# A change to a kernel

A Trainium2 kernel in raw Bass for eight cores. Each change is traced through the code before it is run; then its result is given, and at the end why.

## The inputs

From the reference program:

~~~python
kernel_name = 'mk_macaron_d1_jaxref_4096_70c49c'
~~~

The reference program's inputs, by name, type and shape, before any split over the cores:

~~~text
L0_attn_x: float32 [2, 4096, 4096]
L0_attn_Wq: float32 [4096, 4096]
L0_attn_Wk: float32 [128, 4096]
L0_attn_Wv: float32 [128, 4096]
L0_attn_Wo: float32 [4096, 4096]
L0_ffn_W_base: float32 [4096, 4096]
L0_ffn_b_base: float32 [4096]
L0_ffn_W_router: float32 [8, 4096]
L0_ffn_A: float32 [8, 16, 4096]
L0_ffn_B: float32 [8, 4096, 16]
~~~

## The kernel

This version passes the check below. Parts that the changes do not touch are left out, as marked.

~~~python
import numpy as np
import concourse.bass as bass
import concourse.mybir as mybir
from concourse.bass_utils import run_bass_kernel_spmd
from contextlib import ExitStack
F32 = mybir.dt.float32
BF16 = mybir.dt.bfloat16
AX = mybir.AxisListType
ALU = mybir.AluOpType
ACT = mybir.ActivationFunctionType
D = 4096
NC = 32
H = 32
DH = 128
OWN = 1024
EXT = 1536
NKC = EXT // 128
SCALE = 1.0 / float(np.sqrt(128.0))
EPS = 1e-5
AW = 56784
def resh(ap, shape):
    names = [chr(97 + i) for i in range(len(shape))]
    return ap.rearrange("p (" + " ".join(names) + ") -> p " + " ".join(names),
                        **{n: s for n, s in zip(names, shape)})
class Region:
    def __init__(self, t, off, words):
        self.t, self.off, self.end = t, off, off + words
    def f32(self, words, shape=None):
        o = self.off
        self.off += words
        assert self.off <= self.end, (self.off, self.end)
        ap = self.t[:, o:o + words]
        return resh(ap, shape) if shape else ap
    def bf16(self, n, shape=None):
        ap = self.f32((n + 1) // 2).bitcast(BF16)
        return resh(ap, shape) if shape else ap
    def sub(self, words):
        o = self.off
        self.off += words
        assert self.off <= self.end, (self.off, self.end)
        return Region(self.t, o, words)
    def again(self):
        return Region(self.t, self.off, self.end - self.off)
def program(T):
    nc = bass.Bass("TRN2", target_bir_lowering=False, dynamic_dma_scratch_size=2048)
    dt = lambda n, s, d=F32, k="ExternalInput": nc.dram_tensor(n, s, d, kind=k).ap()
# ... lines 47 to 66 left out
    E = ctx.enter_context
    arena = E(nc.sbuf_tensor("arena", [128, AW], F32))
    PS = E(nc.psum_tensor("PS", [128, 4096], F32))
    bank = lambda b: PS[:, b * 512:(b + 1) * 512]
    bankh = lambda b: PS[:, b * 512:(b + 1) * 512].bitcast(BF16)
    tk = lambda t: slice(t * 512, (t + 1) * 512)
    root = Region(arena, 0, AW)
    cst = root.sub(1488)
    XCR = [root.sub(8192) for _ in range(3)]
    OR = root.sub(16384)
    WR = [root.sub(2048) for _ in range(3)]
    SGR = root.sub(4096)
    KVR = root.sub(4096)
# ... lines 80 to 91 left out
    vmb = cst.bf16(NKC)
    a01 = cst.f32(16)
    eyef = cst.f32(128)
    rst = cst.f32(NC * 8)
# ... lines 96 to 128 left out
    sqr = o1.sub(1024)
    f1["sqs"] = [sqr.again().f32(1024)[:, k * 512:(k + 1) * 512] for k in range(2)]
    vTb = [sqr.bf16(512) for _ in range(2)]
    OT = OR.again().bf16(2 * H * 512, (2, H, 512))
    x1r = XCR[1].again()
    f2 = dict(ar=x1r.bf16(NC * 136, (NC, 136)), bb=x1r.bf16(D),
              xs=[x1r.f32(512) for _ in range(4)], tmp=[x1r.f32(512) for _ in range(2)],
              hw=x1r.bf16(OWN))
    kv2 = KVR.again()
    f2.update(acc1=kv2.f32(1024), acc2=kv2.f32(1024), sqs=[kv2.f32(512) for _ in range(2)],
              rh=kv2.f32(1024))
    FF = {"f1": f1, "wo": f2, "f2": f2}
    kvr = KVR.again()
    krb = kvr.bf16(EXT)
    vext = kvr.bf16(NKC * 130, (NKC, 130))
    tab = [[kvr.f32(512) for _ in range(2)] for _ in range(2)]
    tab = {0: tab[0], 1: tab[1], 2: tabh}
    att = XCR[2].again()
    sgb = [att.bf16(3072) for _ in range(2)]
    rt1 = [att.f32(512) for _ in range(2)]
    rt2 = [att.f32(512) for _ in range(2)]
    qrb = [att.bf16(512) for _ in range(2)]
    utm = [att.f32(128) for _ in range(4)]
    obf = [att.bf16(128) for _ in range(8)]
    usm = [att.f32(8) for _ in range(2)]
    x2v = XCR[2].again().f32(8192)
    xbuf = [KVR.again().f32(4096), x2v[:, 0:4096], x2v[:, 4096:8192], SGR.again().f32(4096)]
    up0 = XCR[0].again().f32(8192)
    x2s = [up0[:, 4096 + k * 1024:4096 + (k + 1) * 1024] for k in range(4)]
    x2s += [x2v[:, k * 1024:(k + 1) * 1024] for k in range(8)]
    upo = OR.again().f32(8192)
    x2s += [upo[:, k * 1024:(k + 1) * 1024] for k in range(8)]
    xc3 = [xc[0], xc[2]]
    NAMES = ["cst", "setup", "cast", "rcopy", "pcopy", "hwcopy", "acczero",
             "moments", "sqrt", "normed", "turned", "mturn", "dmul", "hwt", "evac", "acc",
             "mlow", "mrcol", "mhwt", "mk", "mout", "mstat",
             "sq", "meanback", "varback", "ln", "rs1", "tables", "kvhalf", "krope", "vmul", "vdone",
             "mkv", "mvt", "c1v", "c1p", "mq", "rope", "qadd", "msc", "sig", "mav", "comb", "mtr", "ocopy",
             "c2v", "c2p"]
    NAMES += ["stg%d" % k for k in range(2)] + ["xa%d" % k for k in range(4)] + ["xb%d" % k for k in range(4)]
    NAMES += ["xs%d" % k for k in range(4)] + ["st%d" % k for k in range(4)]
    NAMES += ["rg%d" % k for k in range(8)] + ["ry%d" % k for k in range(20)] + ["cs%d" % k for k in range(2)]
    S = {n: E(nc.semaphore("s_" + n)) for n in NAMES}
    C = {n: 0 for n in NAMES}
    def up(name, key, by=1):
        C[name] += by
        T[name, key] = C[name]
        return S[name], by
    def at(name, key):
        return S[name], T.get((name, key), 1)
    TK, TV, TQ, TO, TF = 32, 33, 34, 66, 98
    halves = [(0, 0), (0, 1), (1, 0), (1, 1), ("wa", 0), ("wa", 1), (2, 0), (2, 1), ("bs", 0), ("bs", 1)]
    halves += [(k, hf) for k in range(3, TO + 7) for hf in range(2)] + [("wa2", 0), ("wa2", 1)]
    halves += [(TO + 7, 0), (TO + 7, 1), ("bs2", 0), ("bs2", 1)]
    halves += [(k, hf) for k in range(TO + 8, TF + 32) for hf in range(2)]
    HALF = {key: m for m, key in enumerate(halves)}
    def half_src(key):
        k, hf = key
        cols = slice(hf * 2048, (hf + 1) * 2048)
        if k in ("wa", "wa2"):
            return wa_h[:, cols]
        if k in ("bs", "bs2"):
# ... lines 191 to 202 left out
    def half_dst(key):
        k, hf = key
        ch = slice(hf * 16, (hf + 1) * 16)
        if k == "wa":
            return f1["ar"][:, ch, 0:128]
        if k == "wa2":
            return f2["ar"][:, ch, 0:128]
        if k == "bs":
            return resh(f1["bb"], (NC, 128))[:, ch, :]
        if k == "bs2":
            return resh(f2["bb"], (NC, 128))[:, ch, :]
        return wring[k % 3][:, ch, :]
    order1 = [(of, t) for t in range(3) for of in range(3)]
# ... lines 216 to 222 left out
    EV = [("f1",) + p for p in order1] + [("wo",) + p for p in ordero] + [("f2",) + p for p in order2]
    EN = {key: n for n, key in enumerate(EV)}
    MM = [("f1",) + p for p in order1] + [("wo",) + p for p in ordero] + [("f2",) + p for p in prods2]
    MN = {key: n for n, key in enumerate(MM)}
    def bank_of(key):
        base = {"f1": 0, "wo": 96, "f2": 96}[key[0]]
        return (MN[key] - base) % 4
    def before_in_bank(key):
        n = MN[key] - 4
        return MM[n] if n >= 0 and (key[0] != "wo" or n >= 96) else None
    tile_last = {}
    for of in range(32):
        tile_last[of] = ("mk", ("f1", of, 2 if of < 29 else 1))
        tile_last[TO + of] = ("mout", ("wo", of, 1))
        tile_last[TF + of] = ("mk", ("f2", of, 1))
    tile_last[TK] = ("mkv", (1, 0))
    tile_last[TV] = ("mkv", (1, 1))
    for h in range(H):
        tile_last[TQ + h] = ("mq", 2 * h + 1)
    xslot = [0, 1, 2, 0, 1, 2, 0, 1, 2, 0, 3, 0]
    x1_seq = [(t, c) for t in (2, 0, 1) for c in range(0, NC, 2)]
    x1_slot = [n % 8 if n < 32 else n % 4 for n in range(48)]
    x1_after, nx = [], 8
    for n in range(48):
        x1_after.append([])
        while nx < 48 and nx - (8 if nx < 36 else 4) <= n:
            x1_after[n].append(nx)
            nx += 1
    x1_of = {}
    for n, (t, c) in enumerate(x1_seq):
        x1_of[(t, c)] = x1_of[(t, c + 1)] = n
    c1 = lambda n: "c1p" if n % 4 == 3 else "c1v"
    MB = {2: (6, 4), 0: (7, 5), 1: (6, 4)}
    x2_seq = [(t, c) for t in range(2) for c in range(0, NC, 2)]
    x2_slot = [n if n < 12 else 12 + (n - 12) % 8 for n in range(32)]
    x2_after, nx = [], 20
    for n in range(32):
        x2_after.append([])
        while nx < 32 and nx - 8 <= n:
            x2_after[n].append(nx)
            nx += 1
    x2_of = {}
    for n, (t, c) in enumerate(x2_seq):
        x2_of[(t, c)] = x2_of[(t, c + 1)] = n
    c2 = lambda n: "c2p" if n % 4 == 3 else "c2v"
    MB2 = {0: (6, 4), 1: (7, 5)}
    NU = 2 * H
    SC_AT = [13, 15, 18, 23, 26, 29]
    SB = [(2,), (3,), (4,), (5,), (0, 1), (6, 7)]
    AV_AT = {0: 0, 4: 1, 16: 2, 21: 3}
    kv_bank = {2: (0, 1), 0: (2, 3), 1: (4, 5)}
    def ext_slot(e):
        return 8 + e if e < 2 else (e - 2 if e < 10 else e)
    def s_col(j, p):
        if 2 <= j <= 5:
            return (j - 2) * 512 + p * 128
        if j < 2:
            return 2048 + j * 256 + p * 128
        return 2560 + (j - 6) * 256 + (p - 2) * 128
    def sc_bank(u, k):
        return 2 + (6 * u + k) % 3
    def sync(sy):
        sy.dma_start(out=eyef, in_=eye_h).then_inc(*up("cst", 0, 16))
        sy.dma_start(out=bh, in_=bb_h).then_inc(*up("cst", 1, 16))
        sy.dma_start(out=vmf, in_=vm_h).then_inc(*up("cst", 2, 16))
        sy.dma_start(out=a01, in_=a01_h).then_inc(*up("cst", 3, 16))
        sy.dma_start(out=rst, in_=wr_h).then_inc(*up("cst", 4, 16))
        def half(*key):
            m = HALF[key]
            if m >= 2:
                sy.wait_ge(*at("cast", m - 2))
            if m in (10, 11):
                sy.wait_ge(*at("normed", 10))
            sy.dma_start(out=stg[m % 2], in_=half_src(key)).then_inc(*up("stg%d" % (m % 2), m, 16))
        def tile(k):
            half(k, 0)
            half(k, 1)
        def piece(i):
            k = xslot[i]
            if i == 10:
                sy.wait_ge(*at("cast", HALF[("bs", 1)]))
            earlier = [j for j in range(i) if xslot[j] == k]
            if earlier:
                sy.wait_ge(*at("normed", earlier[-1]))
            sy.dma_start(out=xbuf[k][:, 0:2048], in_=xp_h[i][:, 0:2048]).then_inc(*up("xa%d" % k, i, 16))
            sy.dma_start(out=xbuf[k][:, 2048:4096], in_=xp_h[i][:, 2048:4096]).then_inc(*up("xb%d" % k, i, 16))
        def residual(n):
# ... lines 310 to 312 left out
            k = n % 4
            if stage == "wo" and n - 96 < 4:
                sy.wait_ge(*at("mq", NU - 1))
            elif n >= 4:
                sy.wait_ge(*at("st%d" % k, n - 4))
# ... lines 318 to 327 left out
        def x1_load(n):
# ... lines 329 to 336 left out
            if n < 8:
                sy.wait_ge(*at("hwcopy", ("f1", 2)))
                sy.wait_ge(*at("mturn", (10, 3)))
                sy.wait_ge(*at("normed", 11))
            sy.dma_start(out=resh(ring4[k], (2, 512)), in_=x1h[t, c:c + 2].rearrange("c p n -> p c n")
                         ).then_inc(*up("rg%d" % k, n, 16))
        def x1_loads_behind(first, count):
            for n in range(first, first + count):
                for m in x1_after[n]:
                    x1_load(m)
# ... lines 347 to 380 left out
        def residual1(n):
            if n < 96:
                residual(n)
# ... lines 384 to 399 left out
        def table(t, j, earlier):
            sy.wait_ge(*at("mk", ("f1", 31, 1)))
            if earlier is not None:
                sy.wait_ge(*at("tables", (earlier, 1)))
            sy.dma_start(out=csr[2 * j], in_=cos_h[t]).then_inc(*up("cs%d" % j, (t, 0), 16))
            sy.dma_start(out=csr[2 * j + 1], in_=sin_h[t]).then_inc(*up("cs%d" % j, (t, 1), 16))
# ... lines 406 to 420 left out
        def x2_load(n):
# ... lines 422 to 428 left out
            if n < 12:
                sy.wait_ge(*at("mtr", NU - 1))
                sy.wait_ge(*at("ocopy", NU - 1))
                sy.wait_ge(*at("comb", (NU - 1, 3)))
                sy.wait_ge(*at("qadd", NU - 1))
                sy.wait_ge(*at("mq", NU - 1))
            else:
                sy.wait_ge(*at("mout", ("wo", 31, 0)))
            sy.dma_start(out=resh(x2s[k], (2, 512)), in_=x2h[t, c:c + 2].rearrange("c p n -> p c n")
                         ).then_inc(*up("ry%d" % k, n, 16))
        def x2_loads_behind(first, count):
            for n in range(first, first + count):
                for m in x2_after[n]:
                    x2_load(m)
        def residualo(n):
            if n < 160:
                residual(n)
# ... lines 446 to 495 left out
        for of in range(3, 32):
            if of > 3 and of + 3 < 32:
                tile(TF + of + 3)
            for t in range(2):
# ... lines 500 to 504 left out
    def gpsimd(q):
# ... lines 506 to 508 left out
        def store(stage, of, t, sums=True):
            n = EN[stage, of, t]
            f = FF[stage]
            xs = f["xs"][n % 4]
            dst = {"f1": x1h, "wo": x2h, "f2": out_h}[stage]
            q.wait_ge(*at("evac", n))
            q.dma_start(out=dst[t, of], in_=xs).then_inc(*up("st%d" % (n % 4), n, 16))
            if sums:
                a1 = f["acc1"][:, tk(t)]
                a2 = f["acc2"][:, tk(t)]
                if (stage, t) in last_sum:
                    q.wait_ge(*at("acc", ("a2", last_sum[stage, t])))
                q.tensor_tensor(a1, a1, xs, ALU.add).then_inc(*up("acc", ("a1", n)))
                q.wait_ge(*at("sq", n))
                q.tensor_tensor(a2, a2, f["sqs"][n % 2], ALU.add).then_inc(*up("acc", ("a2", n)))
                last_sum[stage, t] = n
        for t in range(3):
# ... lines 526 to 530 left out
        def center1(first, count):
            for n in range(first, first + count):
                if n % 4 == 3:
                    t, c = x1_seq[n]
                    q.wait_ge(*at("rg%d" % x1_slot[n], n))
                    q.wait_ge(*at("meanback", ("f1", t)))
                    q.wait_ge(*at("mk", ("f1", 31, t)))
                    q.tensor_tensor(xc[t][:, c:c + 2, :], resh(ring4[x1_slot[n]], (2, 512)),
                                    f1["acc1"][:, tk(t)].unsqueeze(1).broadcast_to([128, 2, 512]),
                                    ALU.subtract).then_inc(*up("c1p", n))
        store("f1", 29, 2, False)
        store("f1", 30, 2, False)
        store("f1", 31, 2, False)
        center1(0, 2)
        store("f1", 29, 0, False)
        center1(2, 5)
        store("f1", 30, 0, False)
        center1(7, 5)
        store("f1", 31, 0, False)
        center1(12, 4)
        store("f1", 29, 1, False)
        center1(16, 5)
        store("f1", 30, 1, False)
        center1(21, 5)
        store("f1", 31, 1, False)
        center1(26, 22)
        for u in range(NU):
            q.wait_ge(*at("rope", u))
            if u >= 2:
                q.wait_ge(*at("sig", (u - 2, 5)))
            q.tensor_tensor(qrb[u % 2], rt1[u % 2], rt2[u % 2], ALU.add).then_inc(*up("qadd", u))
        q.wait_ge(*at("acczero", "wo"))
        q.drain()
        store("wo", 0, 0)
        store("wo", 0, 1)
        for of in range(1, 29):
            for t in range(2):
                store("wo", of, t)
        def center2(first, count):
            for n in range(first, first + count):
                if n % 4 == 3:
                    t, c = x2_seq[n]
                    q.wait_ge(*at("ry%d" % x2_slot[n], n))
                    q.wait_ge(*at("meanback", ("wo", t)))
                    if n >= 8:
                        q.wait_ge(*at("c2v", 2))
                        q.wait_ge(*at("c2p", 3))
                    if n >= 16:
                        q.wait_ge(*at("c2v", 10))
                        q.wait_ge(*at("c2p", 11))
                    q.tensor_tensor(xc3[t][:, c:c + 2, :], resh(x2s[x2_slot[n]], (2, 512)),
                                    f2["acc1"][:, tk(t)].unsqueeze(1).broadcast_to([128, 2, 512]),
                                    ALU.subtract).then_inc(*up("c2p", n))
# ... lines 584 to 597 left out
    def scalar(a):
        def cast(*key, parts=1, behind=None):
            m = HALF[key]
            k, hf = key
            if behind is not None:
                a.wait_ge(*behind)
            a.wait_ge(*at("stg%d" % (m % 2), m))
            if not isinstance(k, str) and k >= 3 and hf == 0:
                a.wait_ge(*at(*tile_last[k - 3]))
            src, dst = resh(stg[m % 2], (16, 128)), half_dst(key)
            n = 16 // parts
            for j in range(parts - 1):
                a.activation(dst[:, j * n:(j + 1) * n, :], src[:, j * n:(j + 1) * n, :], ACT.Copy)
            a.activation(dst[:, 16 - n:16, :], src[:, 16 - n:16, :], ACT.Copy).then_inc(*up("cast", m))
        def tile(k, parts=1):
            cast(k, 0, parts=parts)
            cast(k, 1, parts=parts)
        def deviation(i):
            a.wait_ge(*at("moments", i))
            a.activation(std[i % 2], meanvar[i % 2][:, 1:2], ACT.Sqrt, bias=eps4, scale=4.0).then_inc(*up("sqrt", i))
        def turned(i):
            t, p = i // 4, i % 4
            for g in range(4):
                a.wait_ge(*at("mturn", (i, g)))
                a.activation(xc[t][:, 8 * g:8 * g + 8, p * 128:(p + 1) * 128],
                             resh(bankh(6 + g % 2)[:, 0:1024], (8, 128)), ACT.Copy).then_inc(*up("turned", (i, g)))
        def gate(stage, t):
            if stage == "f2":
                a.wait_ge(*at("mrcol", t))
                if t > 0:
                    a.wait_ge(*at("hwt", (stage, t - 1)))
                a.activation(rcol, bank(6)[:, 0:4], ACT.Copy).then_inc(*up("rcopy", t))
            a.wait_ge(*at("dmul", (stage, t)))
            a.activation(p1, dm, ACT.Sigmoid, scale=2.0)
            a.activation(p2, dm, ACT.Sigmoid, scale=-2.0).then_inc(*up("pcopy", (stage, t)))
        def hwcopy(stage, t):
            a.wait_ge(*at("mhwt", (stage, t)))
            a.activation(FF[stage]["hw"][:, tk(t)], bankh(4)[:, 0:512], ACT.Copy).then_inc(*up("hwcopy", (stage, t)))
        def sq(stage, of, t):
            n = EN[stage, of, t]
            f = FF[stage]
            a.wait_ge(*at("evac", n))
            if stage == "wo" and n - 96 < 2:
                a.wait_ge(*at("acczero", "wo"))
            elif n >= 2:
                a.wait_ge(*at("acc", ("a2", n - 2)))
            a.activation(f["sqs"][n % 2], f["xs"][n % 4], ACT.Square).then_inc(*up("sq", n))
        def late(stage, of, t):
            n = EN[stage, of, t]
            f = FF[stage]
            s = f["sqs"][n % 2].bitcast(BF16)
            a.wait_ge(*at("evac", n))
            ps, po, pt = EV[n - 2]
            if po < 29:
                a.wait_ge(*at("acc", ("a2", n - 2)))
            else:
                a.wait_ge(*at("mstat", (ps, pt, po - 29)))
            a.activation(s[:, 0:512], f["xs"][n % 4], ACT.Copy)
            a.activation(s[:, 512:1024], f["xs"][n % 4], ACT.Square).then_inc(*up("sq", n))
        def stat(stage, t, mb):
            f = FF[stage]
            a.wait_ge(*at("mstat", (stage, t, 2)))
            a.activation(f["acc1"][:, tk(t)], bank(mb), ACT.Copy)
            a.activation(f["acc2"][:, tk(t)], bank(mb), ACT.Square).then_inc(*up("meanback", (stage, t)))
        for i in range(3):
            deviation(i)
# ... lines 664 to 669 left out
        a.wait_ge(*at("cst", 4))
        a.activation(f1["ar"][:, :, 128:136], resh(rst, (NC, 8)), ACT.Copy)
        cast("wa", 0)
        cast("wa", 1)
# ... lines 674 to 716 left out
        def rs1(t):
            a2 = f1["acc2"][:, tk(t)]
            a.wait_ge(*at("varback", ("f1", t)))
            a.activation(a2, a2, ACT.Ln, bias=eps1, scale=1.0).then_inc(*up("ln", ("f1", t)))
            a.wait_ge(*at("ln", ("f1", t)))
            a.activation(a2, a2, ACT.Exp, scale=-0.5).then_inc(*up("rs1", t))
        stat("f1", 1, 6)
        rs1(2)
        rs1(0)
        tile(TQ + 1)
        rs1(1)
        def ocopy(u):
            a.wait_ge(*at("mtr", u))
            if u == 0:
                a.wait_ge(*at("vdone", 1))
                for of, t in ((31, 0), (31, 2), (31, 1), (30, 1), (29, 1)):
                    n = EN["f1", of, t]
                    a.wait_ge(*at("st%d" % (n % 4), n))
                a.wait_ge(*at("c1p", 47))
            a.activation(OT[:, u % 2, u // 2, :], bankh(7)[:, 0:512], ACT.Copy).then_inc(*up("ocopy", u))
        def sigmoid(u, k):
            a.wait_ge(*at("msc", (u, k)))
            if u >= 2:
                a.wait_ge(*at("mav", (u - 2, 3)))
            a.activation(sgb[u % 2][:, k * 512:(k + 1) * 512], bank(sc_bank(u, k)), ACT.Sigmoid,
                         scale=SCALE).then_inc(*up("sig", (u, k)))
        for u in range(NU):
            if u < NU - 1:
                cast(TQ + 2 + u // 2, u % 2, parts=2)
            else:
                cast(TO + 1, 1, parts=2)
            if u >= 2:
                ocopy(u - 2)
            for k in range(6):
                sigmoid(u, k)
        tile(TO + 2)
        ocopy(NU - 2)
        ocopy(NU - 1)
        sq("wo", 0, 0)
        for of in range(1, 29):
            if of > 1:
                tile(TO + of + 2)
            if of == 4:
                a.wait_ge(*at("mq", NU - 1))
                a.activation(f2["ar"][:, :, 128:136], resh(rst, (NC, 8)), ACT.Copy)
            for t in range(2):
                if of == 1 and t == 0:
                    tile(TO + 3)
                    sq("wo", 0, 1)
                sq("wo", of, t)
                if of in (4, 5) and t == 0:
                    name = "wa2" if of == 4 else "bs2"
                    cast(name, 0)
                    cast(name, 1)
# ... lines 771 to 781 left out
        def rs2(t):
            rh = f2["rh"][:, tk(t)]
            a.wait_ge(*at("varback", ("wo", t)))
            a.activation(rh, f2["acc2"][:, tk(t)], ACT.Ln, bias=eps4, scale=4.0).then_inc(*up("ln", ("wo", t)))
            a.wait_ge(*at("ln", ("wo", t)))
            a.activation(rh, rh, ACT.Exp, scale=-0.5).then_inc(*up("rs1", ("wo", t)))
# ... lines 788 to 801 left out
    def vector(v):
# ... lines 803 to 810 left out
        v.drain()
        v.tensor_scalar(bh, bh, 0.5, None, ALU.mult)
        v.memset(f1["acc1"], 0.0)
        v.memset(f1["acc2"], 0.0).then_inc(*up("acczero", "f1"))
        def normalise(i):
# ... lines 816 to 830 left out
            v.tensor_scalar(xnt[j], x, meanvar[j][:, 0:1], rstd[j], ALU.subtract,
                            ALU.mult).then_inc(*up("normed", i))
        arv = resh(PS[:, 4 * 512:6 * 512], (4, 256))
        b8 = lambda x: x.unsqueeze(2).broadcast_to([128, 4, 8])
        def gating(stage, t):
# ... lines 836 to 849 left out
            else:
                v.tensor_tensor(dm, m1, m2, ALU.subtract)
                v.drain()
                v.wait_ge(*at("rcopy", t))
                v.tensor_tensor(dm, dm, rcol, ALU.mult).then_inc(*up("dmul", (stage, t)))
            v.wait_ge(*at("pcopy", (stage, t)))
            v.scalar_tensor_tensor(eq1, eq1, 2.0, b8(p1), ALU.mult, ALU.mult)
# ... lines 857 to 861 left out
            if (stage, t) != ("f1", 0):
                v.wait_ge(*at("mhwt", (stage, t - 1) if t > 0 else ("f1", 2)))
            for p in range(3):
                v.tensor_tensor(h4[:, p], resh(arv[:, p, 0:128], (8, 16)),
                                eq1[:, p, :].unsqueeze(2).broadcast_to([128, 8, 16]), ALU.mult)
            v.tensor_tensor(h4[:, 3], resh(arv[:, 3, 0:128], (8, 16)),
                            eq1[:, 3, :].unsqueeze(2).broadcast_to([128, 8, 16]),
                            ALU.mult).then_inc(*up("hwt", (stage, t)))
        def evac(stage, of, t):
            key = (stage, of, t)
# ... lines 872 to 877 left out
            if stage == "wo":
                v.tensor_tensor(xs, b, xs, ALU.add).then_inc(*up("evac", n))
            elif stage == "f1":
                v.scalar_tensor_tensor(xs, b, bh[:, of:of + 1], xs, ALU.add, ALU.add).then_inc(*up("evac", n))
            else:
                if of == 0:
                    v.wait_ge(*at("rs1", ("wo", t)))
                v.tensor_tensor(b, b, f["rh"][:, tk(t)], ALU.mult)
                v.drain()
                v.scalar_tensor_tensor(xs, b, bh[:, of:of + 1], xs, ALU.add, ALU.add).then_inc(*up("evac", n))
        def varback(stage, t, sb):
            a2 = FF[stage]["acc2"][:, tk(t)]
            v.wait_ge(*at("meanback", (stage, t)))
            v.tensor_tensor(a2, bank(sb), a2, ALU.subtract).then_inc(*up("varback", (stage, t)))
        for i in range(4):
            normalise(i)
# ... lines 894 to 909 left out
        def center1(first, count):
            for n in range(first, first + count):
                if n % 4 != 3:
                    t, c = x1_seq[n]
                    v.wait_ge(*at("rg%d" % x1_slot[n], n))
                    if n % 16 == 0:
                        v.wait_ge(*at("meanback", ("f1", t)))
                        v.wait_ge(*at("mk", ("f1", 31, t)))
                    v.tensor_tensor(xc[t][:, c:c + 2, :], resh(ring4[x1_slot[n]], (2, 512)),
                                    bank(MB[t][0]).unsqueeze(1).broadcast_to([128, 2, 512]),
                                    ALU.subtract).then_inc(*up("c1v", n))
        evac("f1", 29, 2)
        evac("f1", 30, 2)
# ... lines 923 to 936 left out
        evac("f1", 31, 1)
        def tables(t, j):
            a2 = f1["acc2"][:, tk(t)]
            v.wait_ge(*at("cs%d" % j, (t, 1)))
            v.wait_ge(*at("rs1", t))
            v.tensor_tensor(tab[t][0], csr[2 * j], a2, ALU.mult)
            v.tensor_tensor(tab[t][1], csr[2 * j + 1], a2, ALU.mult).then_inc(*up("tables", (t, 1)))
            v.drain()
        def rotate(src, tb, r1, r2):
            v.tensor_tensor(r1, src, tb[0], ALU.mult)
            v.tensor_tensor(r2[0:64], src[64:128], tb[1][0:64], ALU.mult)
            return v.tensor_tensor(r2[64:128], src[0:64], tb[1][64:128], ALU.mult)
        def keys(t):
            v.wait_ge(*at("mkv", (t, 0)))
            if t == 2:
                v.wait_ge(*at("c1v", 30))
                v.wait_ge(*at("c1p", 31))
            rotate(bank(kv_bank[t][0]), tab[t], f1["tmp"][0], f1["tmp"][1]).then_inc(*up("kvhalf", (t, 0)))
            v.drain()
            v.tensor_tensor(krb[:, tk(t)], f1["tmp"][0], f1["tmp"][1], ALU.add).then_inc(*up("krope", t))
        def values(t):
            j = t % 2
            v.wait_ge(*at("mkv", (t, 1)))
            if t == 2:
                v.wait_ge(*at("mstat", ("f1", 1, 2)))
            if t == 0:
                v.wait_ge(*at("mvt", 2))
            v.tensor_tensor(vTb[j], bank(kv_bank[t][1]), f1["acc2"][:, tk(t)],
                            ALU.mult).then_inc(*up("vmul", t))
        def values_back(t):
            sl = slice(t * 4, t * 4 + 4)
            v.wait_ge(*at("mvt", t))
            v.tensor_tensor(vext[:, sl, 0:128], resh(bankh(7)[:, 0:512], (4, 128)),
                            vmb[:, sl].unsqueeze(2).broadcast_to([128, 4, 128]), ALU.mult)
            v.tensor_copy(vext[:, sl, 128:129], vmb[:, sl].unsqueeze(2)).then_inc(*up("vdone", t))
        center1(26, 3)
        varback("f1", 1, 4)
        tables(2, 0)
        center1(29, 3)
        keys(2)
        center1(32, 4)
        values(2)
        center1(36, 3)
        tables(0, 1)
        values_back(2)
        keys(0)
        center1(39, 4)
        values(0)
        center1(43, 5)
        v.memset(vext[:, :, 129:130], 0.0)
        values_back(0)
        tables(1, 0)
        keys(1)
        values(1)
        values_back(1)
        def rope(u):
            j = u % 2
            v.wait_ge(*at("mq", u))
            if u >= 2:
                v.wait_ge(*at("qadd", u - 2))
            rotate(bank(j), tab[j], rt1[j], rt2[j]).then_inc(*up("rope", u))
        def combine(u, p):
            U = bank(5 + p % 2)
            j = p % 2
            sm = usm[j]
            s0 = U[:, 128:129]
            win = bass.AP(s0.tensor, s0.offset, [s0.ap[0], (130, 2), (130, 2)])
            Q = (u % 2) * 4 + p
            ob = obf[(u % 2) * 4 + p]
            v.wait_ge(*at("mav", (u, p)))
            v.reduce_sum(sm[:, 0:2], win, axis=AX.X)
            v.drain()
            v.reciprocal(sm[:, 2:4], sm[:, 0:2])
            v.drain()
            v.tensor_tensor(sm[:, 4:6], sm[:, 2:4], a01[:, 2 * Q:2 * Q + 2], ALU.mult)
            v.drain()
            v.tensor_tensor(sm[:, 6:7], sm[:, 4:5], sm[:, 5:6], ALU.add)
            r1, r2 = utm[2 * j], utm[2 * j + 1]
            v.tensor_scalar(r1, U[:, 0:128], sm[:, 4:5], None, ALU.mult)
            v.drain()
            v.scalar_tensor_tensor(r2, U[:, 130:258], sm[:, 6:7], r1, ALU.mult, ALU.add)
            v.drain()
            if u >= 2 and p == 0:
                v.wait_ge(*at("mtr", u - 2))
            v.scalar_tensor_tensor(ob, U[:, 260:388], sm[:, 5:6], r2,
                                   ALU.mult, ALU.add).then_inc(*up("comb", (u, p)))
        for u in range(NU + 1):
            if u < NU:
                rope(u)
            if u >= 1:
                for p in range(4):
                    combine(u - 1, p)
        v.wait_ge(*at("mav", (NU - 1, 3)))
        v.memset(f2["acc1"], 0.0)
        v.memset(f2["acc2"], 0.0).then_inc(*up("acczero", "wo"))
        for of, t in ordero[:58]:
            evac("wo", of, t)
        def center2(first, count):
            for n in range(first, first + count):
                if n % 4 != 3:
                    t, c = x2_seq[n]
                    v.wait_ge(*at("ry%d" % x2_slot[n], n))
                    if n % 16 == 0:
                        v.wait_ge(*at("meanback", ("wo", t)))
                    if n == 8:
                        v.wait_ge(*at("c2p", 3))
                    if n == 16:
                        v.wait_ge(*at("c2p", 11))
                    v.tensor_tensor(xc3[t][:, c:c + 2, :], resh(x2s[x2_slot[n]], (2, 512)),
                                    bank(MB2[t][0]).unsqueeze(1).broadcast_to([128, 2, 512]),
                                    ALU.subtract).then_inc(*up("c2v", n))
        evac("wo", 29, 0)
        evac("wo", 30, 0)
        evac("wo", 31, 0)
        varback("wo", 0, 4)
        center2(0, 3)
# ... lines 1053 to 1068 left out
    def tensor(t_):
        pe = t_
        def weights(k, c):
            if c == 0:
                pe.wait_ge(*at("cast", HALF[(k, 0)]))
            if c == 16:
                pe.wait_ge(*at("cast", HALF[(k, 1)]))
# ... lines 1076 to 1090 left out
        def lowrank(stage, xct, t, p):
            b, o = 4 + p // 2, (p % 2) * 256
            dst = bank(b)[:, o:o + 136]
            ar = FF[stage]["ar"]
            cols = slice(p * 128, (p + 1) * 128)
            if stage == "f1":
                pe.wait_ge(*at("turned", (4 * t + p, 3)))
                if t == 0 and p == 0:
                    pe.wait_ge(*at("cast", HALF[("wa", 1)]))
                if t > 0 and p == 0:
                    pe.wait_ge(*at("hwcopy", ("f1", t - 1)))
                if t > 0 and p == 2:
                    pe.wait_ge(*at("hwt", ("f1", t - 1)))
            else:
                if t == 0 and p == 0:
                    pe.wait_ge(*at("cast", HALF[("bs2", 1)]))
                    pe.wait_ge(*at("varback", ("wo", 0)))
                if t == 0 and p == 2:
                    pe.wait_ge(*at("varback", ("wo", 1)))
                if t == 1 and p == 0:
                    pe.wait_ge(*at("hwcopy", ("f2", 0)))
            for c in range(NC - 1):
                pe.matmul(dst, xct[:, c, cols], ar[:, c, :], start=(c == 0), stop=False)
            pe.matmul(dst, xct[:, 31, cols], ar[:, 31, :], start=False, stop=True).then_inc(*up("mlow", (stage, t, p)))
        def rcolumn(t):
            rh = f2["rh"][:, tk(t)]
            pe.wait_ge(*at("rs1", ("wo", t)))
            if t == 1:
                pe.wait_ge(*at("rcopy", 0))
            for p in range(3):
                pe.matmul(bank(6)[:, p:p + 1], rh[0:1, p * 128:(p + 1) * 128], one1[0:1, 0:1], start=True, stop=True)
            pe.matmul(bank(6)[:, 3:4], rh[0:1, 384:512], one1[0:1, 0:1], start=True,
                      stop=True).then_inc(*up("mrcol", t))
        def gtrans(stage, t):
            pe.wait_ge(*at("hwt", (stage, t)))
            for p in range(3):
                pe.transpose(bankh(4)[:, p * 128:(p + 1) * 128], hwt[:, p * 128:(p + 1) * 128], idb)
            pe.transpose(bankh(4)[:, 384:512], hwt[:, 384:512], idb).then_inc(*up("mhwt", (stage, t)))
        def products(key, xct, k, between=None, stop=False, last=True):
            w = wring[k % 3]
            b = bank(bank_of(key))
# ... lines 1132 to 1134 left out
            for c in range(NC):
                weights(k, c)
                mm = pe.matmul(b, w[:, c, :], xct[:, c, :], start=(c == 0), stop=(stop and c == NC - 1))
                if c == NC - 1:
                    mm.then_inc(*up("mout" if stop else "mk", key))
                if between is not None:
                    between(c)
        def bias(key):
            stage, of, t = key
            f = FF[stage]
            if of < 3:
                pe.wait_ge(*at("hwcopy", (stage, t)))
            pe.matmul(bank(bank_of(key)), f["bb"][:, of * 128:(of + 1) * 128], f["hw"][:, tk(t)], start=False,
                      stop=True).then_inc(*up("mout", key))
# ... lines 1149 to 1161 left out
        def lowranks(t):
            for p in range(4):
                lowrank("f1", xc[t], t, p)
# ... lines 1165 to 1198 left out
        def stat1(t, n):
            def between(c):
                if c == 18:
                    if n == 0 and t == 2:
                        pe.wait_ge(*at("turned", (11, 3)))
                        pe.wait_ge(*at("hwcopy", ("f1", 2)))
                        pe.wait_ge(*at("hwt", ("f1", 2)))
                    stat("f1", t, n, *MB[t])
            return between
        def stat11(c):
            if c == 18:
                pe.wait_ge(*at("c1v", 14))
                pe.wait_ge(*at("varback", ("f1", 2)))
                stat("f1", 1, 0, *MB[1])
        def group1(of, t, between=None):
            products(("f1", of, t), xc[t], of, between)
            bias(("f1", of, t))
# ... lines 1216 to 1223 left out
        group1(31, 1, stat11)
        def keyval(t, which, between=None):
            k = (TK, TV)[which]
            w = wring[k % 3]
# ... lines 1228 to 1238 left out
            for c in range(NC):
# ... lines 1240 to 1242 left out
                weights(k, c)
                mm = pe.matmul(bank(b), w[:, c, :], xc[t][:, c, :], start=(c == 0), stop=(c == NC - 1))
                if c == NC - 1:
                    mm.then_inc(*up("mkv", (t, which)))
                if between is not None:
                    between(c)
        def vtrans(t):
            pe.wait_ge(*at("vmul", t))
            if t == 2:
                pe.wait_ge(*at("c1v", 30))
                pe.wait_ge(*at("c1p", 31))
            if t == 0:
                pe.wait_ge(*at("vdone", 2))
            if t == 1:
                pe.wait_ge(*at("vdone", 0))
            for p in range(3):
                pe.transpose(bankh(7)[:, p * 128:(p + 1) * 128], vTb[t % 2][:, p * 128:(p + 1) * 128], idb)
            pe.transpose(bankh(7)[:, 384:512], vTb[t % 2][:, 384:512], idb).then_inc(*up("mvt", t))
        def stat12(c):
            if c == 10:
                stat("f1", 1, 1, *MB[1])
            if c == 18:
                stat("f1", 1, 2, *MB[1])
        keyval(2, 0, stat12)
        keyval(2, 1)
        keyval(0, 0)
        keyval(0, 1)
        vtrans(2)
        def queries(u, between=None):
            h, hf = u // 2, u % 2
            w = wring[(TQ + h) % 3]
            if u >= 2:
                pe.wait_ge(*at("rope", u - 2))
            else:
                pe.wait_ge(*at(*(("kvhalf", (2, 0)) if u == 0 else ("vmul", 2))))
            for c in range(NC):
                if h == 0 and c % 2 == 0:
                    n = x1_of[(hf, c)]
                    pe.wait_ge(*at(c1(n), n))
                weights(TQ + h, c)
                mm = pe.matmul(bank(u % 2), w[:, c, :], xc[hf][:, c, :], start=(c == 0), stop=(c == NC - 1))
                if c == NC - 1:
                    mm.then_inc(*up("mq", u))
                if between is not None:
                    between(c)
        def score(u, k):
            b = sc_bank(u, k)
            js = SB[k]
            nq = 512 if len(js) == 1 else 256
            if k == 0:
                pe.wait_ge(*at("qadd", u))
            if u == 0 and k < 3:
                pe.wait_ge(*at("vdone", 1))
            else:
                pe.wait_ge(*at("sig", (u, k - 3) if k >= 3 else (u - 1, k + 3)))
            for i, j in enumerate(js):
                s = ext_slot(4 * (u % 2) + j)
                q0 = 0 if j <= 5 else 256
                mm = pe.matmul(bank(b)[:, i * nq:(i + 1) * nq], krb[:, s * 128:(s + 1) * 128],
                               qrb[u % 2][:, q0:q0 + nq], start=True, stop=True)
                if i == len(js) - 1:
                    mm.then_inc(*up("msc", (u, k)))
        def weigh(u, p):
            b = bank(5 + p % 2)
            if p == 0:
                pe.wait_ge(*at("sig", (u, 5)))
            if p >= 2:
                pe.wait_ge(*at("comb", (u, p - 2)))
            elif u > 0:
                pe.wait_ge(*at("comb", (u - 1, p + 2)))
            for i in range(6):
                j = 2 * (p // 2) + i
                o = s_col(j, p)
                mm = pe.matmul(b[:, (i // 2) * 130:(i // 2) * 130 + 130], sgb[u % 2][:, o:o + 128],
                               vext[:, ext_slot(4 * (u % 2) + j), :], start=(i % 2 == 0), stop=(i % 2 == 1))
            mm.then_inc(*up("mav", (u, p)))
        def otrans(u):
            pe.wait_ge(*at("comb", (u, 3)))
            if u > 0:
                pe.wait_ge(*at("ocopy", u - 1))
            for p in range(3):
                pe.transpose(bankh(7)[:, p * 128:(p + 1) * 128], obf[(u % 2) * 4 + p], idb)
            pe.transpose(bankh(7)[:, 384:512], obf[(u % 2) * 4 + 3], idb).then_inc(*up("mtr", u))
        def attend(u):
            def between(c):
                if u >= 1 and c in AV_AT:
                    weigh(u - 1, AV_AT[c])
                if u >= 2 and c == 2:
                    otrans(u - 2)
                if u < NU and c in SC_AT:
                    score(u, SC_AT.index(c))
            return between
        queries(0)
        keyval(1, 0)
        keyval(1, 1)
        vtrans(0)
        vtrans(1)
        for u in range(NU - 1):
            queries(u + 1, attend(u))
        def first(t, u, between):
            pe.wait_ge(*at("ocopy", u - 3))
            pe.wait_ge(*at("rope", u - 2 if t == 1 else u - 1))
            w = wring[TO % 3]
            for c in range(31):
                weights(TO, c)
                pe.matmul(bank(t), w[:, c, :], OT[:, t, c, :], start=(c == 0), stop=False)
                between(c)
        def last_head(t):
            pe.wait_ge(*at("ocopy", NU - 2 + t))
            pe.matmul(bank(t), wring[TO % 3][:, 31, :], OT[:, t, 31, :], start=False,
                      stop=True).then_inc(*up("mout", ("wo", 0, t)))
        first(0, NU - 1, attend(NU - 1))
        first(1, NU, attend(NU))
        last_head(0)
        otrans(NU - 1)
        def stat2(t, n):
            def between(c):
                if c == 18:
                    if n == 0 and t == 0:
                        pe.wait_ge(*at("sig", (NU - 1, 5)))
                        pe.wait_ge(*at("comb", (NU - 1, 3)))
                    stat("wo", t, n, *MB2[t])
            return between
        for of in range(1, 29):
            for t in range(2):
                if of == 1:
                    pe.wait_ge(*at("sig", (NU - 1, 3 + t)))
                products(("wo", of, t), OT[:, t], TO + of, stop=True)
                if of == 1 and t == 0:
                    last_head(1)
        products(("wo", 29, 0), OT[:, 0], TO + 29, stop=True)
# ... lines 1374 to 1377 left out
        products(("wo", 31, 1), OT[:, 1], TO + 31, stat2(1, 1), stop=True)
        def centred(t, between=None):
            def run(c):
                if between is not None:
                    between(c)
                if c % 2 == 1 and c < 31:
                    n = x2_of[(t, c + 1)]
                    pe.wait_ge(*at(c2(n), n))
            pe.wait_ge(*at(c2(16 * t), 16 * t))
            return run
        def group2(of, t, between=None):
            products(("f2", of, t), xc3[t], TF + of, between)
        group2(0, 0, centred(0, stat2(1, 2)))
# ... lines 1391 to 1414 left out
    with nc.Block() as block:
# ... lines 1416 to 1418 left out
        block.vector(vector)
        block.tensor(tensor)
    return nc, ctx
def build():
    T = {}
    program(T)[1].close()
    known = dict(T)
    made = program(T)
    assert known == T
    return made
def _rope_tables(pos):
    inv = 1.0 / (10000.0 ** (np.arange(0, DH, 2, dtype=np.float32) / np.float32(DH)))
    f = np.outer(pos.astype(np.float32), inv)
    cos = np.zeros((len(pos), DH), dtype=np.float32)
    sin = np.zeros((len(pos), DH), dtype=np.float32)
    cos[:, 0::2] = np.cos(f); cos[:, 1::2] = np.cos(f)
    sin[:, 0::2] = np.sin(f); sin[:, 1::2] = np.sin(f)
    return cos, sin
def _tiles(w):
    o, i = w.shape
    return np.ascontiguousarray(
        w.reshape(o // 128, 128, i // 128, 128).transpose(0, 3, 2, 1)).reshape(o // 128, 128, i)
def kernel(L0_attn_x, L0_attn_Wq, L0_attn_Wk, L0_attn_Wv, L0_attn_Wo,
           L0_ffn_W_base, L0_ffn_b_base, L0_ffn_W_router, L0_ffn_A, L0_ffn_B):
    x = np.asarray(L0_attn_x, np.float32)
    B, S, _ = x.shape
# ... lines 1445 to 1504 left out
~~~

## The check

Each version is built for the chip and then run in the instruction-level simulator with its race detector on. The run must end, and the outputs must be finite and agree with the reference within bounds. A version can fail by a data race, a semaphore race, a deadlock, NaN or inf, wrong values, a read of memory that it has not written, or a refusal by the build. The simulator fills memory that was never written with NaN and refuses most reads of bytes that still belong to an earlier tile. The race detector takes semaphore waits and drains, with what follows from them, as order. Queue order serves between TensorE's matmuls and transposes, except in the row-tile case below; on another engine it does not order a compute instruction's write after an earlier compute instruction's read, whatever the distance. It also counts as data races, when nothing orders them, two engines on one PSUM bank and 32-partition quadrant, reads included; two matmuls from different row tiles of one tiling mode into one bank and quadrant; and two Pool instructions in which different Q7 cores both read or both write the same 16 partitions, the cores being counted from each operand's start partition. A wait on an engine's compute instruction covers its earlier compute instructions. Most reads of SBUF or PSUM bytes last written under another tensor's name are refused, padding included.

## Change 1, to the kernel above

~~~diff
--- before.py
+++ after.py
@@ -150,7 +150,7 @@
     qrb = [att.bf16(512) for _ in range(2)]
     utm = [att.f32(128) for _ in range(4)]
     obf = [att.bf16(128) for _ in range(8)]
-    usm = [att.f32(8) for _ in range(2)]
+    usm = [att.f32(16) for _ in range(2)]
     x2v = XCR[2].again().f32(8192)
     xbuf = [KVR.again().f32(4096), x2v[:, 0:4096], x2v[:, 4096:8192], SGR.again().f32(4096)]
     up0 = XCR[0].again().f32(8192)
@@ -163,7 +163,7 @@
              "moments", "sqrt", "normed", "turned", "mturn", "dmul", "hwt", "evac", "acc",
              "mlow", "mrcol", "mhwt", "mk", "mout", "mstat",
              "sq", "meanback", "varback", "ln", "rs1", "tables", "kvhalf", "krope", "vmul", "vdone",
-             "mkv", "mvt", "c1v", "c1p", "mq", "rope", "qadd", "msc", "sig", "mav", "comb", "mtr", "ocopy",
+             "mkv", "mvt", "c1v", "c1p", "mq", "rope", "qshift", "qmul", "qadd", "msc", "sig", "mav", "comb", "mtr", "ocopy",
              "c2v", "c2p"]
     NAMES += ["stg%d" % k for k in range(2)] + ["xa%d" % k for k in range(4)] + ["xb%d" % k for k in range(4)]
     NAMES += ["xs%d" % k for k in range(4)] + ["st%d" % k for k in range(4)]
@@ -267,9 +267,9 @@
     c2 = lambda n: "c2p" if n % 4 == 3 else "c2v"
     MB2 = {0: (6, 4), 1: (7, 5)}
     NU = 2 * H
-    SC_AT = [13, 15, 18, 23, 26, 29]
+    SC_AT = [13, 15, 18, 21, 24, 27]
     SB = [(2,), (3,), (4,), (5,), (0, 1), (6, 7)]
-    AV_AT = {0: 0, 4: 1, 16: 2, 21: 3}
+    AV_AT = {2: 0, 4: 1, 14: 2, 17: 3}
     kv_bank = {2: (0, 1), 0: (2, 3), 1: (4, 5)}
     def ext_slot(e):
         return 8 + e if e < 2 else (e - 2 if e < 10 else e)
@@ -555,6 +555,11 @@
         store("f1", 31, 1, False)
         center1(26, 22)
         for u in range(NU):
+            q.wait_ge(*at("qshift", u))
+            if u == 0:
+                q.wait_ge(*at("tables", (1, 1)))
+            q.tensor_tensor(rt2[u % 2], rt2[u % 2], tab[u % 2][1], ALU.mult).then_inc(*up("qmul", u))
+            q.wait_ge(*at("qmul", u))
             q.wait_ge(*at("rope", u))
             if u >= 2:
                 q.wait_ge(*at("sig", (u - 2, 5)))
@@ -740,7 +745,16 @@
                 a.wait_ge(*at("mav", (u - 2, 3)))
             a.activation(sgb[u % 2][:, k * 512:(k + 1) * 512], bank(sc_bank(u, k)), ACT.Sigmoid,
                          scale=SCALE).then_inc(*up("sig", (u, k)))
+        def qshift(u):
+            a.wait_ge(*at("mq", u))
+            if u == 0:
+                a.wait_ge(*at("vdone", 1))
+            if u >= 2:
+                a.wait_ge(*at("qadd", u - 2))
+            a.activation(rt2[u % 2][0:64], bank(u % 2)[64:128], ACT.Copy)
+            a.activation(rt2[u % 2][64:128], bank(u % 2)[0:64], ACT.Copy).then_inc(*up("qshift", u))
         for u in range(NU):
+            qshift(u)
             if u < NU - 1:
                 cast(TQ + 2 + u // 2, u % 2, parts=2)
             else:
@@ -994,38 +1008,40 @@
             v.wait_ge(*at("mq", u))
             if u >= 2:
                 v.wait_ge(*at("qadd", u - 2))
-            rotate(bank(j), tab[j], rt1[j], rt2[j]).then_inc(*up("rope", u))
+            v.tensor_tensor(rt1[j], bank(j), tab[j][0], ALU.mult).then_inc(*up("rope", u))
         def combine(u, p):
-            U = bank(5 + p % 2)
-            j = p % 2
-            sm = usm[j]
-            s0 = U[:, 128:129]
-            win = bass.AP(s0.tensor, s0.offset, [s0.ap[0], (130, 2), (130, 2)])
+            sm = usm[p // 2]
+            s0 = bank(5)[:, 128:129]
+            win = bass.AP(s0.tensor, s0.offset, [s0.ap[0], (512, 2), (130, 2), (130, 2)])
             Q = (u % 2) * 4 + p
-            ob = obf[(u % 2) * 4 + p]
-            v.wait_ge(*at("mav", (u, p)))
-            v.reduce_sum(sm[:, 0:2], win, axis=AX.X)
+            v.wait_ge(*at("mav", (u, p + 1)))
+            v.reduce_sum(resh(sm[:, 0:4], (2, 2)), win, axis=AX.X)
             v.drain()
-            v.reciprocal(sm[:, 2:4], sm[:, 0:2])
+            v.reciprocal(sm[:, 4:8], sm[:, 0:4])
             v.drain()
-            v.tensor_tensor(sm[:, 4:6], sm[:, 2:4], a01[:, 2 * Q:2 * Q + 2], ALU.mult)
+            v.tensor_tensor(sm[:, 8:12], sm[:, 4:8], a01[:, 2 * Q:2 * Q + 4], ALU.mult)
             v.drain()
-            v.tensor_tensor(sm[:, 6:7], sm[:, 4:5], sm[:, 5:6], ALU.add)
-            r1, r2 = utm[2 * j], utm[2 * j + 1]
-            v.tensor_scalar(r1, U[:, 0:128], sm[:, 4:5], None, ALU.mult)
+            v.tensor_tensor(sm[:, 12:14], resh(sm[:, 8:12], (2, 2))[:, :, 0], resh(sm[:, 8:12], (2, 2))[:, :, 1],
+                            ALU.add)
+            for i in range(2):
+                v.tensor_scalar(utm[2 * i], bank(5 + i)[:, 0:128], sm[:, 8 + 2 * i:9 + 2 * i], None, ALU.mult)
             v.drain()
-            v.scalar_tensor_tensor(r2, U[:, 130:258], sm[:, 6:7], r1, ALU.mult, ALU.add)
+            for i in range(2):
+                v.scalar_tensor_tensor(utm[2 * i + 1], bank(5 + i)[:, 130:258], sm[:, 12 + i:13 + i], utm[2 * i],
+                                       ALU.mult, ALU.add)
             v.drain()
             if u >= 2 and p == 0:
                 v.wait_ge(*at("mtr", u - 2))
-            v.scalar_tensor_tensor(ob, U[:, 260:388], sm[:, 5:6], r2,
-                                   ALU.mult, ALU.add).then_inc(*up("comb", (u, p)))
+            for i in range(2):
+                v.scalar_tensor_tensor(obf[(u % 2) * 4 + p + i], bank(5 + i)[:, 260:388],
+                                       sm[:, 9 + 2 * i:10 + 2 * i], utm[2 * i + 1],
+                                       ALU.mult, ALU.add).then_inc(*up("comb", (u, p + i)))
         for u in range(NU + 1):
             if u < NU:
                 rope(u)
             if u >= 1:
-                for p in range(4):
-                    combine(u - 1, p)
+                combine(u - 1, 0)
+                combine(u - 1, 2)
         v.wait_ge(*at("mav", (NU - 1, 3)))
         v.memset(f2["acc1"], 0.0)
         v.memset(f2["acc2"], 0.0).then_inc(*up("acczero", "wo"))
@@ -1273,6 +1289,7 @@
             w = wring[(TQ + h) % 3]
             if u >= 2:
                 pe.wait_ge(*at("rope", u - 2))
+                pe.wait_ge(*at("qshift", u - 2))
             else:
                 pe.wait_ge(*at(*(("kvhalf", (2, 0)) if u == 0 else ("vmul", 2))))
             for c in range(NC):
@@ -1327,7 +1344,7 @@
             def between(c):
                 if u >= 1 and c in AV_AT:
                     weigh(u - 1, AV_AT[c])
-                if u >= 2 and c == 2:
+                if u >= 2 and c == 6:
                     otrans(u - 2)
                 if u < NU and c in SC_AT:
                     score(u, SC_AT.index(c))
@@ -1342,6 +1359,7 @@
         def first(t, u, between):
             pe.wait_ge(*at("ocopy", u - 3))
             pe.wait_ge(*at("rope", u - 2 if t == 1 else u - 1))
+            pe.wait_ge(*at("qshift", u - 2 if t == 1 else u - 1))
             w = wring[TO % 3]
             for c in range(31):
                 weights(TO, c)
~~~

### Trace

1. Hunks, in order.
 - `usm` entries grow from 8 to 16 words in the XCR[2] region.
 - Semaphores `qshift` and `qmul` are added.
 - `SC_AT` and `AV_AT` move the columns at which scores and weighings are interleaved.
 - Pool gains an in-place multiply of `rt2[u % 2]` by `tab[u % 2][1]`.
 - ScalarE gains `qshift(u)`: it reads `bank(u % 2)` and writes `rt2[u % 2]` with the partition halves swapped.
 - VectorE's `rope(u)` keeps only the cosine product into `rt1`; `combine` handles two banks (5 and 6) at a time.
 - TensorE gains waits on `qshift` in `queries` and `first`; `otrans` moves from column 2 to column 6.

2. Space. Growth is 16 words in `att`. The printed list is sgb 3072, rt1 1024, rt2 1024, qrb 512, utm 512, obf 512 and usm 32, in all 6688 words out of 8192. It fits.

3. Scores and weighings. At u = 5, `attend(5)` does weigh(4,0) at c=2, weigh(4,1) at c=4, `otrans(3)` at c=6, score(5,0) at 13, weigh(4,2) at 14, score(5,1) at 15, weigh(4,3) at 17, then scores at 18, 21, 24 and 27. No column value is lost within 0..30, so `first` with its 31 columns also runs all of them.

4. Could the paired `combine` starve TensorE? combine(u,0) waits `mav (u, 1)`. That needs weigh(u,0) and weigh(u,1), which wait only `comb (u-1, 2)` and `comb (u-1, 3)`. Then weigh(u,2) waits `comb (u, 0)`, produced by combine(u,0), and combine(u,2) waits `mav (u, 3)`. There is no cycle.

5. Does weigh(u,2) overwrite bank 5 too soon? The last loop in combine reads bank 5 with i=0 and then bank 6 with i=1. `comb (u, p)` fires on the i=0 instruction, after which only bank 6 is read. weigh(u,3) on bank 6 waits `comb (u, 1)`. Both are ordered.

6. Operands of combine. `win` steps 512 words (bank 5 to bank 6), then 130 and 130, with dim 0 untouched, so it covers columns 128, 258, 258 and 388 in each bank: the same pair sums as before. The output is four words, [p0 w0, p0 w1, p1 w0, p1 w1]. `a01[:, 2 * Q:2 * Q + 4]` has Q at most 6, so it ends at 16, the tile's width. The sums in 12:14 and scalars 8+2i, 12+i and 9+2i match the old formula. Drains separate each producer from its reader, the pair instruction into 12:14 being read after the later drain. `utm[2 * i + 1]` is rewritten only after the next combine's drains. This closes.

7. Can the new waits on ScalarE deadlock? qshift(u) waits `mq u` at the head of iteration u. queries(u) interleaves attend(u-1), whose scores wait `sig (u-1, k-3)` or `sig (u-2, k+3)`; ScalarE issues those in iterations u-1 and u-2, before qshift(u). Its weights TQ + u//2 were cast by iteration u-3, or before the loop for the first two heads. otrans(u-3) waits `ocopy u-4`, also issued earlier. Pool's score input needs `qshift u`, `rope u` and `sig (u-2, 5)`, all reachable before score(u,0) at c=13 of queries(u+1). At the end, `first(0, 63, ...)` waits `qshift 62`, and `first(1, 64, ...)` waits `qshift 62`, while qshift(63) needs only `mq 63`. bank(1) is overwritten by `first(1, ...)`, which waits `rope u - 2` = 62 and `qshift` 62.

8. Correction to step 7: for t=1, u = NU = 64, so u - 2 = 62; for t=0, u = 63 and u - 1 = 62. bank(0) was used by queries 62, so t=0 is covered. bank(1) was used by queries 63. Is its read finished before first(1) starts? `attend(63)` runs inside first(0) and includes score(63,0), which waits `qadd 63`, which follows `rope 63` and `qshift 63`. TensorE passes it before first(1), so this closes.

9. `rt2` producers. qshift(0) waits `vdone 1`, which follows the transposes and hence the key/value matmuls on xc[2]. Later trips wait `qadd u-2`, after Pool's last read of that buffer. Pool waits `qshift u`, then `qmul u` before adding. Every byte is written by the two half copies before the multiply. The multiply touches SBUF only, so Pool's lack of PSUM access is respected. `tab` is guarded by `tables (1, 1)`; tables(0,1) precedes it on VectorE, and the drain in `tables` comes after.

10. Now `bank(u % 2)` itself. Two engines read it: ScalarE with `a.activation(rt2[u % 2][0:64], bank(u % 2)[64:128], ACT.Copy)` and its partner, and VectorE with `v.tensor_tensor(rt1[j], bank(j), tab[j][0], ALU.mult)`. What orders them? For u=0, ScalarE waits `mq 0` and `vdone 1`; VectorE runs rope(0) after its own values_back(1) and waits `mq 0`. vdone(1) precedes rope(0) but does not follow it, so neither read waits for the other.

11. A middle trip, u = 20: qshift waits `mq 20` and `qadd 18`; rope waits `mq 20` and `qadd 18`. The two wait sets are identical, with no `rope` wait in qshift and no `qshift` wait in rope. Only Pool and TensorE join them, afterwards. At u = 63 the same holds.

12. Does the overlap count for reads only? rope covers all 128 partitions of the bank, and the two copies cover quadrants 2–3 and then 0–1. The Trainium skill's PSUM page states that ScalarE reads with VectorE reads in one bank and quadrant raise `PSUM_COLLISION`, and that colliding reads return wrong data. The check counts such reads as a data race. Before the change VectorE alone read this bank via `rotate`, so the hazard is introduced here.

13. Weighing. Space, deadlock, combine indexing and `rt2` ordering all close. The unordered ScalarE and VectorE reads of bank 0 at u = 0, repeated on every trip, have no closing line and do not depend on any omitted line. The forecast is a data race as a PSUM bank conflict, first met at qshift(0) against rope(0).

Verdict before the run: it fails with a data race (chance of passing: 4 in 100).

### Result

The version failed with a data race.

~~~text
PsumBankConflict: PSUM bank conflict (core 0): Activation READ(PS) and the earlier DVE READ(PS) both use PSUM bank 0, partitions 64-95, and nothing orders them: the earlier instruction is DVE instruction #348 and engine Activation is only synchronized with DVE instructions through #347.
Prior Instruction I-6997 : DVE TensorTensor out=[dt.float32@arena_set+20944:[[56784, 128], [1, 512]]] in=[dt.float32@PS_set:[[4096, 128], [1, 512]], dt.float32@arena_set+54236:[[56784, 128], [1, 512]]] op=AluOpType.mult  update:S[s_rope]++1
Current Instruction I-3985 : ACT Activation out=[dt.float32@arena_set+21968:[[56784, 64], [1, 512]]] in=[dt.float32@PS_set+262144:[[4096, 64], [1, 512]], 0, 1, 0] func=ActivationFunctionType.Copy 
~~~

## Trying a fix

Steps 10 to 12 found this fault. `I-6997` is the DVE cosine product of `rope(0)`, DVE #348; `I-3985` is the ACT copy of bank 0 partitions 64-127 in `qshift(0)`. Activation knows DVE only through #347, the `vdone` 1 instruction. `qshift(u)` needs `rope u`.

~~~diff
--- before.py
+++ after.py
@@ -747,4 +747,5 @@
                          scale=SCALE).then_inc(*up("sig", (u, k)))
         def qshift(u):
+            a.wait_ge(*at("rope", u))
             a.wait_ge(*at("mq", u))
             if u == 0:
~~~

The wait puts both ScalarE copies after the VectorE read of the same bank on every trip. The new risk is a cycle: `rope(u)` needs `mq u`, `qadd u-2` and `combine(u-2, 2)`, and these rest on ScalarE work of iterations before u, so none appears. No space or count changes. Pool's last reads of `tab` precede the reuse of KVR through `qadd 63` and `msc`. A second fault in the paired `combine` remains possible but was not found. Chance of passing: 90 in 100.

The patched version passed the check.

The run confirms that the added wait closes the fault on every trip and that no deadlock or second fault follows in the check; the patched version was not run on a chip. The patch cures the fault and keeps the whole change. It gives up the overlap of the ScalarE copies with the VectorE product on one bank. The waits on `mq` and `vdone` in `qshift` are now implied by `rope u`. Either order of the two reads would satisfy the rule: a wait in `rope(u)` on `qshift u` instead would also order them, though it was not run.

## Why change 1 failed

The deciding rule stands in the check's terms and on the Trainium skill's PSUM page: two engines may not touch one bank and 32-partition quadrant at once, reads included. A shared wait on the producing matmul does not order its two readers.

Before the change only VectorE read these query banks, through `rotate`. A chip would be harmed if the reads overlap, which two engines released by the same count invite. No run here shows it on a chip.

The trace in hindsight. The forecast was right, and by the real cause. Steps 10 to 12 decided it: the wait sets of `qshift` and `rope`, then the rule on reads.

Step 4 is false in "which wait only `comb (u-1, 2)` and `comb (u-1, 3)`": weigh(u,0) also waits `sig (u, 5)`. Step 7 is false in "qshift(63) needs only `mq 63`": it also waits `qadd 61`. Both awaited counts come from earlier work, so no cycle follows. Step 7's bank(1) claim is completed in step 8. Step 9 is false for u = 1 in "Later trips wait `qadd u-2`": that wait begins at u = 2, and `qshift(1)` uses the other `rt2` buffer, after `qshift(0)` on the same engine has waited `vdone 1`.

The `xc[2]` remark in step 9 rests on a definition left out. The failing run settles only the u = 0 pair; later trips were not run past it. The patched version keeps the moved columns, the paired `combine`, the Pool multiply and the old waits of `qshift`. Its pass supports the conclusions of steps 2 to 9 in the check, though no run tested one of those hunks alone.

To carry over. When work on a PSUM bank is split so that a second engine also reads the same 32-partition quadrant of it, look for a wait, direct or through other engines, that orders the two reads against each other; a shared wait on the producing matmul does not.
